# A change to a kernel

A Trainium2 kernel in raw Bass. Each change is traced through the code before it is run; then its result is given, and at the end why.

## The inputs

The reference program's inputs, by name, type and shape:

~~~text
x: float32 [64, 256, 256]
adj: int32 [64, 256, 256]
L0_gnn_W: float32 [256, 256]
L0_gnn_a: float32 [512, 1]
L0_ffn_W_in: float32 [256, 1160]
L0_ffn_conv_w: float32 [640, 4]
L0_ffn_conv_b: float32 [640]
L0_ffn_dt_bias: float32 [8]
L0_ffn_A_log: float32 [8]
L0_ffn_D: float32 [8]
L0_ffn_norm_w: float32 [512]
L0_ffn_W_out: float32 [512, 256]
L0_ffn_W_lin: float32 [256, 256]
L0_ffn_b_lin: float32 [256]
L1_gnn_adj: float32 [1]
L1_gnn_weight: float32 [4, 256, 256]
L1_gnn_bias: float32 [256]
L1_ffn_gate_w: float32 [256, 8]
L1_ffn_gate_b: float32 [8]
L1_ffn_w1: float32 [8, 256, 1024]
L1_ffn_b1: float32 [8, 1024]
L1_ffn_w2: float32 [8, 1024, 256]
L1_ffn_b2: float32 [8, 256]
~~~

## The kernel

This version passes the check below. Parts that the changes do not touch are left out, as marked.

~~~python
from contextlib import ExitStack
import concourse.bass as bass
from concourse import mybir
ALU = mybir.AluOpType
ACT = mybir.ActivationFunctionType
F32 = mybir.dt.float32
BF16 = mybir.dt.bfloat16
I32 = mybir.dt.int32
F32R = mybir.dt.float32r
AX = mybir.AxisListType
P = 128
EPS = 1e-5
NEG_BIG = -9000000000000000.0
NEG_MASK = -1e30
SLOPE = 0.2
def need(eng, sem, n):
    if isinstance(n, int) and n <= 0:
        return
    eng.wait_ge(sem, n)
class Chain:
    def __init__(self, sem, per):
        self.sem, self.per, self.n = sem, per, 0
    def start(self):
        self.n = 0
    def link(self, eng, ins, b, carrier=None):
        self.n += 1
        assert self.n <= self.per
        ins.then_inc(self.sem, 1)
        eng.wait_ge(self.sem, b * self.per + self.n)
        if carrier:
            carrier(eng)
    def end(self):
        assert self.n == self.per, self.n
def graph_mamba_moe(nc, io, out):
    x_d, xt_d, adj_d, adjt_d = io["x"], io["xT"], io["adj"], io["adjT"]
    NB, N, D = x_d.shape
    T = N // P
    DK = D // P
    DIN = io["L0_ffn_W_out"].shape[0]
    H = io["L0_ffn_D"].shape[0]
    HD = DIN // H
    XB = DIN // P
    CONVC = io["L0_ffn_conv_w"].shape[0]
    TAPS = io["L0_ffn_conv_w"].shape[1]
    NS = (CONVC - DIN) // 2
    CB = CONVC // P
    R = io["L1_gnn_weight"].shape[0]
    E = io["L1_ffn_gate_w"].shape[1]
    FB = (io["moe_dn"].shape[1] - D) // D
    FF = FB * P
    NT = NB * N
    CAP = -(-5 * NT // (4 * E))
    SLOTS = E * CAP
    TG = 2
    GROUP = TG * P
    TILES = NT // GROUP + E - 1
    TE = CAP // GROUP
    SPARE = TILES * GROUP
    RING = 4
    WUP = D // P * FF + FB
    WDN = FB * D + D
    ROW = D + 4
    assert T == 2 and DK == 2 and XB == 4 and CB == XB + 1 and H == 2 * XB and 2 * NS == P
    assert R == 4 and E == 8 and CAP % GROUP == 0 and NT % GROUP == 0 and D % P == 0 and TILES <= P and NB >= 4
    EXPO = (2, 5, 3, 4)
    TRI = N + P
    ctx = ExitStack()
    with ctx:
        ctx.enter_context(nc.allow_non_contiguous_dma(reason="a few small vectors, one value to a partition"))
        def sb(name, shape, dt=F32):
            return ctx.enter_context(nc.sbuf_tensor(name, shape, dt))
        def sem(name):
            return ctx.enter_context(nc.semaphore(name))
        bank = [ctx.enter_context(nc.psum_tensor(f"bank{i}", [P, 512], F32)) for i in range(8)]
        rows_d = nc.dram_tensor("token_rows", [NT, ROW], F32, kind="Internal").ap()
        ids_d = nc.dram_tensor("slot_ids", [SLOTS + SPARE + NT, 1], I32, kind="Internal").ap()
        identf = sb("identf", [P, P])
        identb = sb("identb", [P, P], BF16)
        onesb = sb("onesb", [P, P], BF16)
        triub = sb("triub", [P, P], BF16)
# ... lines 81 to 85 left out
        BEATS = 384
# ... lines 87 to 89 left out
        WS = D + 2
# ... lines 91 to 105 left out
        gate_b = sb("gate_b", [P, T, E])
        rev = sb("rev", [P, T, E])
        lim = sb("lim", [P, T, E])
        base = sb("base", [P, E])
        tokf = sb("tokf", [P, T])
# ... lines 111 to 114 left out
        def pair(name, dt=F32, n=D):
            return sb(name, [P, 2, n], dt)
# ... lines 117 to 126 left out
        mv = [sb(f"mv{i}", [P, T, 2]) for i in range(4)]
        ve = [sb(f"ve{i}", [P, T]) for i in range(5)]
        rstd = [sb(f"rstd{i}", [P, T]) for i in range(5)]
# ... lines 130 to 154 left out
        row = sb("row", [P, T, ROW])
        xn3, xn3T = pair("xn3"), pair("xn3T", F32, N)
        lg, lg2, ge, eq, rv = (sb(n_, [P, T, E]) for n_ in ("lg", "lg2", "ge", "eq", "rv"))
        oh = sb("oh", [P, T, E])
        ohb = sb("ohb", [P, T, E], BF16)
        cum, cumo, limo = (sb(n_, [P, T, E]) for n_ in ("cum", "cumo", "limo"))
        lmax, gsum, grec, gmax, rmax, prb, slot1, lm, kept, tr1, df, kd = (
            sb(n_, [P, T]) for n_ in
            ("lmax", "gsum", "grec", "gmax", "rmax", "prb", "slot1", "lm", "kept", "tr1", "df", "kd"))
        slot = sb("slot", [P, T], I32)
        tid = sb("tid", [P, T], I32)
# ... lines 166 to 186 left out
        def hid(f):
            return hid_all[:, f, :]
# ... lines 189 to 196 left out
        rstd_ready = [sem(f"rstd_ready{i}") for i in range(5)]
        ch1, ch1b, ch2, ch3, chr_ = (Chain(sem(n_), k_) for n_, k_ in
                                     (("dve_gat", 5), ("dve_gat_norm", 2), ("dve_mamba", 5), ("dve_rel", 2),
                                      ("dve_route", 15)))
# ... lines 201 to 216 left out
        xn3_ready, xn3_turned, xn3T_ready, gate_made, lg_ready, ge_ready, oh_ready, cum_made, base_ready = map(
            sem, ("xn3_ready", "xn3_turned", "xn3T_ready", "gate_made", "lg_ready", "ge_ready", "oh_ready", "cum_made",
                  "base_ready"))
        row_ready, slot_ready, rows_out, x3_out, ids_set, ids_out = map(
            sem, ("row_ready", "slot_ready", "rows_out", "x3_out", "ids_set", "ids_out"))
# ... lines 222 to 230 left out
        def by_tile(a):
            return a.rearrange("(t p) d -> p t d", p=P)
        def col(a):
            return a.rearrange("(h o) -> h o", o=1)
# ... lines 235 to 258 left out
        rows_v = rows_d.rearrange("(b t p) d -> b p t d", t=T, p=P)
        x3_v = out[0:NT, :].rearrange("(b t p) d -> b p t d", t=T, p=P)
        ids_v = ids_d[0:SLOTS + SPARE, :].rearrange("(r c) o -> r (c o)", c=GROUP)
        sites = [0]
        def carry(eng):
            sites[0] += 1
            beat = beats[:, sites[0] % BEATS:sites[0] % BEATS + 1]
            if eng is pool_engine[0]:
                return nc.gpsimd.tensor_tensor(beat, mhalf[:, 0:1], mhalf[:, 0:1], ALU.mult)
            else:
                nc.vector.memset(beat, 0.0)
        pool_engine = [None]
        def rounds(eng, step):
            step(0, None, None)
            step(1, 0, None)
            with eng.Fori(2, NB) as k:
                step(k, k - 1, k - 2)
            step(None, NB - 1, NB - 2)
            step(None, None, NB - 1)
        def tiles(eng, body):
            full = TILES // RING - 1
            for n in range(RING):
                body(n, n, n // 2, 0)
            with eng.Fori(1, full) as r:
                for q in range(RING):
                    body(RING * r + q, q, 2 * r + q // 2, r)
            for n in range(RING * full, TILES):
                body(n, n % RING, n // 2, n // RING)
        block = ctx.enter_context(nc.Block())
        @block.sync
        def _(sp):
            for dst, src in small:
                sp.dma_start(dst[:] if not isinstance(dst, bass.AP) else dst, src).then_inc(loads, 16)
            def step(b1_, b2_, b3_):
                if b1_ is not None:
                    need(sp, noedge_ready, b1_)
                    sp.dma_start(adj[:], adj_v[b1_]).then_inc(adj_in, 16)
                if b2_ is not None:
                    need(sp, masks_ready, b2_)
                    sp.dma_start(adjt[:], adjt_v[b2_]).then_inc(adjt_in, 16)
                if b3_ is not None:
                    sp.wait_ge(x3_ready, b3_ + 1)
                    sp.dma_start(x3_v[b3_], row[:, :, 0:D]).then_inc(x3_out, 16)
                    sp.wait_ge(row_ready, b3_ + 1)
                    sp.dma_start(rows_v[b3_], row[:]).then_inc(rows_out, 16)
            step(0, None, None)
            step(1, 0, None)
            with sp.Fori(2, NB) as k:
                step(k, k - 1, k - 2)
            step(None, NB - 1, NB - 2)
            step(None, None, NB - 1)
        @block.gpsimd
        def _(pool):
# ... lines 312 to 316 left out
            gp.memset(row[:], 0.0)
# ... lines 318 to 330 left out
            for i, part in enumerate((0, 32, 64)):
# ... lines 332 to 335 left out
                gp.affine_select(selneg[:], selneg[:], [[-1, H], [0, N]], ALU.not_equal, -1.0, base=-part,
                                 channel_multiplier=1).then_inc(built, 1)
            gp.iota(base[:], [[CAP, E]], base=0, channel_multiplier=0, allow_small_or_imprecise_dtypes=True)
            gp.iota(lim[:], [[0, T], [CAP, E]], base=CAP, channel_multiplier=0, allow_small_or_imprecise_dtypes=True)
            gp.iota(rev[:], [[0, T], [-1, E]], base=E, channel_multiplier=0, allow_small_or_imprecise_dtypes=True)
            gp.iota(tokf[:], [[P, T]], base=-N, channel_multiplier=1, allow_small_or_imprecise_dtypes=True)
# ... lines 342 to 344 left out
            gp.iota(ids_init[:], [[1, (SLOTS + SPARE) // P]], base=NT,
                    channel_multiplier=(SLOTS + SPARE) // P).then_inc(built, 1)
            pool.wait_ge(built, 5)
            pool.dma_start(ids_d[0:SLOTS + SPARE, :].rearrange("(p f) o -> p (f o)", p=P), ids_init[:]).then_inc(ids_set, 16)
            pool.wait_ge(ids_set, 16)
            def rsqrt(i, b):
                pool.wait_ge(var_ready[i], b + 1)
                gp.tensor_tensor(rstd[i][:], ve[i][:], mhalf[:], ALU.pow).then_inc(rstd_ready[i], 1)
            def edge_masks(first, last):
                for r in range(first, last):
                    ins = gp.tensor_scalar(masks[:, :, r, :], adjt[:], float(r + 1), None, ALU.is_equal)
                return ins
            def step(b1_, b2_, b3_):
                if b1_ is not None:
                    rsqrt(0, b1_)
                if b3_ is not None:
                    pool.wait_ge(part_v, b3_ + 1)
                if b2_ is not None:
                    if isinstance(b2_, int) and b2_ == 0:
                        pool.wait_ge(loads, 16 * len(small))
                        pool.dma_start(w_up[0][:], io["moe_up"][0:P, :]).then_inc(up_in[0], 16)
                        pool.dma_start(w_dn[0][:], io["moe_dn"][0:P, :]).then_inc(dn_in[0], 16)
                    pool.wait_ge(x1_ready, b2_ + 1)
                    need(pool, x2_ready, b2_)
                    for t in range(T):
                        last = gp.tensor_tensor(x1b[:, t, :], x1[:, t, :], b_lin[:], ALU.add)
                    last.then_inc(x1b_ready, 1)
                if b1_ is not None:
                    pool.wait_ge(adj_in, 16 * (b1_ + 1))
                    need(pool, e_ready, b1_)
                    carry(pool)
                    gp.tensor_scalar(noedge[:], adj[:], 0.0, NEG_BIG, ALU.is_le, ALU.mult).then_inc(noedge_ready, 1)
                if b2_ is not None:
                    pool.wait_ge(xdt_ready, 2 * b2_ + 2)
                if b3_ is not None:
                    pool.wait_ge(h_made, 4 * b3_ + 4)
                    pool.wait_ge(x2_ready, b3_ + 1)
                    need(pool, x3_ready, b3_)
                    for t in range(T):
                        last = gp.tensor_tensor(x2b[:, t, :], x2[:, t, :], b_rel[:], ALU.add)
                    last.then_inc(x2b_ready, 1)
                if b2_ is not None:
                    pool.wait_ge(adjt_in, 16 * (b2_ + 1))
                    carry(pool)
                    edge_masks(0, R - 1)
                if b3_ is not None:
                    rsqrt(3, b3_)
                if b2_ is not None:
                    edge_masks(R - 1, R).then_inc(masks_ready, 1)
                if b1_ is not None:
                    rsqrt(1, b1_)
                if b2_ is not None:
                    pool.wait_ge(y2_ready, 2 * b2_ + 2)
                    need(pool, out_made, b2_)
                    gp.tensor_tensor(y2h[:], y2[:, 0:2, :], y2[:, 2:4, :], ALU.add).then_inc(y2h_ready, 1)
                    pool.wait_ge(y2h_ready, b2_ + 1)
                    gp.tensor_tensor(y2s[:], y2h[:, 0, :], y2h[:, 1, :], ALU.add).then_inc(y2s_ready, 1)
                if b2_ is not None:
                    rsqrt(4, b2_)
                if b3_ is not None:
                    pool.wait_ge(slot_ready, b3_ + 1)
                    carry(pool)
                    for t in range(T):
                        gp.indirect_dma_start(
                            ids_d, bass.IndirectOffsetOnAxis(slot[:, t:t + 1], 0), tid[:, t:t + 1], None,
                        ).then_inc(ids_out, 16)
                if b2_ is not None:
                    rsqrt(2, b2_)
            rounds(pool, step)
            def fetch_up(n):
                gp.indirect_dma_start(
                    w_up[n % 2][:], None, io["moe_up"], bass.IndirectOffsetOnAxis(w_row[:, n:n + 1], 0),
                ).then_inc(up_in[n % 2], 16)
            def fetch_down(n):
                gp.indirect_dma_start(
                    w_dn[n % 2][:], None, io["moe_dn"], bass.IndirectOffsetOnAxis(w_row[:, n:n + 1], 0),
                ).then_inc(dn_in[n % 2], 16)
            def gather(n):
                for j in range(TG):
                    gp.indirect_dma_start(
                        xg[n % RING][:, j, :], None, rows_d, bass.IndirectOffsetOnAxis(idc[:, j, n:n + 1], 0),
                    ).then_inc(gath[n % RING], 16)
            def scatter(n):
                pool.wait_ge(yo_ready, n + 1)
                carry(pool)
                for j in range(TG):
                    gp.indirect_dma_start(
                        out, bass.IndirectOffsetOnAxis(ids[:, j, n:n + 1], 0), yo[n % 2][:, j, :], None,
                    ).then_inc(put[n % 2], 16)
            pool.wait_ge(ids_out, 16 * T * NB)
            pool.wait_ge(rowi_ready, 1)
            carry(pool)
            gp.indirect_dma_start(idr, None, ids_v, bass.IndirectOffsetOnAxis(rowi[:], 0)).then_inc(idr_in, 16)
            pool.wait_ge(rows_out, 16 * NB)
            pool.wait_ge(x3_out, 16 * NB)
            pool.wait_ge(ids_ready, 1)
# ... lines 441 to 460 left out
            for i in range(2):
                pool.wait_ge(put[i], 16 * TG * ((TILES + 1 - i) // 2))
        @block.scalar
        def _(act):
            def copy(dst, src):
                return nc.scalar.activation(dst, src, ACT.Copy)
            def tap(c, b):
                src = bank[2][:, 0:N] if c == XB else bank[3 + c // 2][:, (c % 2) * N:(c % 2 + 1) * N]
                return nc.scalar.activation(conv[:, c, :], src, ACT.Identity, bias=conv_b[:, c:c + 1],
                                            scale=conv_w[:, c, TAPS - 1:TAPS])
            act.wait_ge(loads, 16 * len(small))
            nc.scalar.activation(a_neg[:, 0:1], a_log[:], ACT.Exp).then_inc(prep_a, 1)
            def h_part(c, b):
                need(act, gy_made, b)
                act.wait_ge(h_made, 4 * b + c + 1)
                copy(hT[:, 0, 512 * c:512 * (c + 1)], bank[6 + c][:, :]).then_inc(hT_ready, 1)
            def step(b1_, b2_, b3_):
# ... lines 478 to 480 left out
                if b2_ is not None:
# ... lines 482 to 485 left out
                    act.wait_ge(dt_act, 3 * b2_ + 1)
                    nc.scalar.activation(dt_exp[:], dt_abs[:], ACT.Exp, scale=-1.0).then_inc(dt_act, 1)
                    need(act, xs_ready, b2_)
                    tap(XB, b2_).then_inc(tap_ready, 1)
# ... lines 490 to 560 left out
                if b3_ is not None:
                    act.wait_ge(xn3_turned, b3_ + 1)
                    copy(xn3T[:], bank[7][:, :]).then_inc(xn3T_ready, 1)
                if b1_ is not None:
                    act.wait_ge(xn1_turned, b1_ + 1)
# ... lines 566 to 574 left out
                if b3_ is not None:
                    act.wait_ge(lg_ready, b3_ + 1)
                    nc.scalar.activation(ge[:], lg2[:], ACT.Exp).then_inc(ge_ready, 1)
            rounds(act, step)
            def turn(n):
                for k in range(DK):
                    act.wait_ge(xg_turned, DK * n + k + 1)
                    ins = copy(xgT[:, k, :], bank[6 + k][:, 0:GROUP])
                ins.then_inc(xgT_ready, 1)
            def body(n, q, half, lap):
                act.wait_ge(up_in[q % 2], 16 * (half + 1))
                for f in range(FB):
                    act.wait_ge(up_made, FB * n + f + 1)
                    if f == 0 and not (isinstance(n, int) and n == 0):
                        need(act, down_made, TG * n)
                    nc.scalar.activation(hid(f), bank[f % 4][:, 0:GROUP], ACT.Relu,
                                         bias=b1[q % 2][:, f:f + 1]).then_inc(hid_ready, 1)
                if not (isinstance(n, int) and n == TILES - 1):
                    turn(n + 1)
# ... lines 594 to 596 left out
        def _(dve):
# ... lines 598 to 626 left out
            def deviation(i, src, chain, b):
                for t in range(T):
                    ins = v.bn_stats(stats[i][:, t, :], src[:, t, :])
                chain.link(dve, ins, b, carry)
                for t in range(T):
                    ins = v.bn_aggr(mv[i][:, t, :], stats[i][:, t, :])
                chain.link(dve, ins, b)
                v.tensor_scalar(ve[i][:], mv[i][:, :, 1], EPS, None, ALU.add).then_inc(var_ready[i], 1)
            def normalise(i, dst, src, done, b):
                dve.wait_ge(rstd_ready[i], b + 1)
                for t in range(T):
                    ins = v.tensor_scalar(dst[:, t, :], src[:, t, :], mv[i][:, t, 0:1], rstd[i][:, t:t + 1],
                                          ALU.subtract, ALU.mult)
                ins.then_inc(done, 1)
            def taps(c, b):
                src = bank[2][:, 0:N] if c == XB else bank[3 + c // 2][:, (c % 2) * N:(c % 2 + 1) * N]
                first = {XB: 0, 0: 3, 1: 6, 2: 9, 3: 12}[c]
                for k in range(1, TAPS):
                    v.scalar_tensor_tensor(conv[:, c, k:N], src[:, 0:N - k], conv_w[:, c, TAPS - 1 - k:TAPS - k],
                                           conv[:, c, k:N], ALU.mult, ALU.add).then_inc(conv_ready, 1)
                    dve.wait_ge(conv_ready, 15 * b + first + k)
            def weigh(pairs, b):
                for j in pairs:
                    dve.wait_ge(decay_ready, 8 * b + 2 * j + 2)
                    v.tensor_tensor(decay[:, 2 * j:2 * j + 2, :], decay[:, 2 * j:2 * j + 2, :],
                                    g[:, 0:TRI].unsqueeze(1).broadcast_to([P, 2, TRI]), ALU.mult).then_inc(m_ready, 1)
            def remainder(b):
                dve.wait_ge(part_a, b + 1)
                v.tensor_tensor(xp[1][:], xn2[:], xp_hi, ALU.subtract).then_inc(part_v, 1)
            def step(b1_, b2_, b3_):
                for chain in (ch1, ch1b, ch2, ch3, chr_):
# ... lines 658 to 711 left out
                if b3_ is not None:
# ... lines 713 to 720 left out
                    deviation(3, row[:, :, 0:D], chr_, b3_)
# ... lines 722 to 754 left out
                if b3_ is not None:
                    dve.wait_ge(gate_made, b3_ + 1)
                    lk = lambda ins: chr_.link(dve, ins, b3_)
                    three = lambda a: a.unsqueeze(2).broadcast_to([P, T, E])
                    lk(v.tensor_tensor(lg[:], bank[6][:, 0:T * E].rearrange("p (t e) -> p t e", t=T), gate_b[:], ALU.add))
                    lk(v.tensor_reduce(lmax[:], lg[:], AX.X, ALU.max))
                    v.tensor_tensor(lg2[:], lg[:], three(lmax[:]), ALU.subtract).then_inc(lg_ready, 1)
                    dve.wait_ge(ge_ready, b3_ + 1)
                    v.tensor_reduce(gsum[:], ge[:], AX.X, ALU.add)
                    lk(v.tensor_reduce(gmax[:], ge[:], AX.X, ALU.max))
                    v.reciprocal(grec[:], gsum[:])
                    lk(v.tensor_tensor(eq[:], ge[:], three(gmax[:]), ALU.is_equal))
                    v.tensor_tensor(prb[:], gmax[:], grec[:], ALU.mult)
                    lk(v.tensor_tensor(rv[:], eq[:], rev[:], ALU.mult))
                    lk(v.tensor_reduce(rmax[:], rv[:], AX.X, ALU.max))
                    need(dve, cum_made, b3_)
                    v.tensor_tensor(ohb[:], rev[:], three(rmax[:]), ALU.is_equal).then_inc(oh_ready, 1)
                    v.tensor_tensor(oh[:], rev[:], three(rmax[:]), ALU.is_equal)
                    need(dve, ids_out, 16 * T * b3_)
                    lk(v.tensor_scalar(tokf[:], tokf[:], float(N), None, ALU.add))
                    v.tensor_copy(tid[:], tokf[:])
                    v.tensor_scalar(tr1[:], tokf[:], float(SLOTS + SPARE + 1), None, ALU.add)
                    dve.wait_ge(cum_made, b3_ + 1)
                    v.tensor_tensor(limo[:], lim[:], oh[:], ALU.mult)
                    lk(v.tensor_tensor(cum[:], bank[7][:, 0:T * E].rearrange("p (t e) -> p t e", t=T),
                                       base[:].unsqueeze(1).broadcast_to([P, T, E]), ALU.add))
                    v.tensor_tensor(base[:], base[:], bank[7][:, T * E:T * E + E], ALU.add).then_inc(base_ready, 1)
                    lk(v.tensor_tensor(cumo[:], cum[:], oh[:], ALU.mult))
                    v.tensor_reduce(lm[:], limo[:], AX.X, ALU.add)
                    lk(v.tensor_reduce(slot1[:], cumo[:], AX.X, ALU.add))
                    v.tensor_tensor(kept[:], slot1[:], lm[:], ALU.is_le)
                    lk(v.tensor_tensor(df[:], slot1[:], tr1[:], ALU.subtract))
                    lk(v.tensor_tensor(kd[:], kept[:], df[:], ALU.mult))
                    lk(v.scalar_tensor_tensor(df[:], kd[:], -1.0, tr1[:], ALU.add, ALU.add))
                    v.tensor_copy(slot[:], df[:]).then_inc(slot_ready, 1)
                    v.tensor_copy(row[:, :, D:D + 1], mv[3][:, :, 0:1])
                    v.tensor_copy(row[:, :, D + 1], rstd[3][:])
                    v.tensor_tensor(row[:, :, D + 2], prb[:], kept[:], ALU.mult).then_inc(row_ready, 1)
                if b2_ is not None:
                    dve.wait_ge(out_made, b2_ + 1)
                    v.tensor_scalar(ve[4][:], bank[5][:, 0:T], 1.0 / DIN, EPS, ALU.mult, ALU.add).then_inc(var_ready[4], 1)
                    dve.wait_ge(rstd_ready[4], b2_ + 1)
                    dve.wait_ge(x1b_ready, b2_ + 1)
                    if b3_ is not None:
# ... lines 799 to 807 left out
            dve.wait_ge(base_ready, NB)
# ... lines 809 to 822 left out
            chp.end()
            v.tensor_scalar(owner[:], owner[:], float(E - 1), float(P), ALU.min, ALU.mult).then_inc(owner_ready, 1)
            dve.wait_ge(owner_ready, 1)
            v.tensor_scalar(w_row[:], owner[:], part_no[:], None, ALU.add).then_inc(w_row_ready, 1)
# ... lines 827 to 832 left out
            def normalise_group(n, q, lap):
                dve.wait_ge(gath[q], 16 * TG * (lap + 1))
                if not (isinstance(n, int) and n == 0):
                    dve.wait_ge(xg_turned, DK * n)
                for j in range(TG):
                    ins = v.tensor_scalar(xgn[:, j, :], xg[q][:, j, 0:D], xg[q][:, j, D:D + 1], xg[q][:, j, D + 1:D + 2],
                                          ALU.subtract, ALU.mult)
                ins.then_inc(xgn_ready, 1)
# ... lines 841 to 866 left out
        def _(pe):
# ... lines 868 to 885 left out
            def turn_pair(dst, src):
                for k in range(DK):
                    for t in range(T):
                        ins = turn(dst[:, k * N + t * P:k * N + (t + 1) * P], src[:, t, k * P:(k + 1) * P], identf[:])
                return ins
            def project(dst, first, width=P):
                for k in range(DK):
                    ins = mm(dst, w_in[:, k, first:first + width], xn1T[:, k, :], start=k == 0, stop=k == DK - 1)
                return ins
            def relate(t):
                for r in range(R):
                    for d in range(DK):
                        ins = mm(bank[6][:, t * D:(t + 1) * D], hT[:, d, r * N + t * P:r * N + (t + 1) * P],
                                 w_rel[:, r, d, :], start=r == 0 and d == 0, stop=r == R - 1 and d == DK - 1)
                return ins
# ... lines 901 to 921 left out
            def step(b1_, b2_, b3_):
# ... lines 923 to 953 left out
                if b3_ is not None:
                    pe.wait_ge(part_v, b3_ + 1)
                    pe.wait_ge(masks_ready, b3_ + 1)
                    for d in range(DK):
                        for c in range(2):
                            if d == 0:
                                need(pe, base_ready, b3_)
# ... lines 961 to 1034 left out
                if b3_ is not None:
                    pe.wait_ge(xn3T_ready, b3_ + 1)
                    for u in range(T):
                        for k in range(DK):
                            ins = mm(bank[6][:, u * E:(u + 1) * E], xn3T[:, k, u * P:(u + 1) * P],
                                     gate_w[:, k, :], start=k == 0, stop=k == DK - 1)
                    ins.then_inc(gate_made, 1)
                for t in range(T):
                    if b2_ is not None:
# ... lines 1044 to 1048 left out
                if b3_ is not None:
                    pe.wait_ge(oh_ready, b3_ + 1)
                    mm(bank[7][:, 0:E], triub[:], ohb[:, 0, :], start=True, stop=True)
                    for first in (E, 2 * E):
                        mm(bank[7][:, first:first + E], onesb[:], ohb[:, 0, :], start=True, stop=False)
                        ins = mm(bank[7][:, first:first + E], triub[:] if first == E else onesb[:], ohb[:, 1, :],
                                 start=False, stop=True)
                    ins.then_inc(cum_made, 1)
                if b2_ is not None:
                    pe.wait_ge(y2s_ready, b2_ + 1)
# ... lines 1059 to 1067 left out
            def turn_group(n):
                pe.wait_ge(xgn_ready, n + 1)
                if not (isinstance(n, int) and n == 0):
                    pe.wait_ge(xgT_ready, n)
                for k in range(DK):
                    for j in range(TG):
                        ins = turn(bank[6 + k][:, j * P:(j + 1) * P], xgn[:, j, k * P:(k + 1) * P], identf[:])
                    ins.then_inc(xg_turned, 1)
# ... lines 1076 to 1102 left out
INPUTS = ['x', 'adj', 'L0_gnn_W', 'L0_gnn_a', 'L0_ffn_W_in', 'L0_ffn_conv_w', 'L0_ffn_conv_b', 'L0_ffn_dt_bias',
          'L0_ffn_A_log', 'L0_ffn_D', 'L0_ffn_norm_w', 'L0_ffn_W_out', 'L0_ffn_W_lin', 'L0_ffn_b_lin',
          'L1_gnn_weight', 'L1_gnn_bias', 'L1_ffn_gate_w', 'L1_ffn_gate_b']
def by_partition(w, b):
    import numpy as np
    experts, rows, cols = w.shape
    w = w.reshape(experts, rows // P, P, cols).transpose(0, 2, 1, 3).reshape(experts * P, -1)
    return np.ascontiguousarray(np.concatenate([w, b.reshape(experts * P, -1)], axis=1))
def kernel(**inputs):
# ... lines 1112 to 1123 left out
    for name, a in given.items():
        arrays[f"in_{name}"] = a
        io[name] = nc.dram_tensor(f"in_{name}", a.shape, mybir.dt.from_np(a.dtype), kind="ExternalInput").ap()
# ... lines 1127 to 1129 left out
    out = nc.dram_tensor("out", (tokens + slots, d), F32, kind="ExternalOutput").ap()
# ... lines 1131 to 1134 left out
~~~

## The check

Each version is built for the chip and then run in the instruction-level simulator with its race detector on. The run must end, and the outputs must be finite and agree with the reference within bounds. A version can fail by a data race, a semaphore race, a deadlock, NaN or inf, wrong values, a read of memory that it has not written, or a refusal by the build. The simulator fills memory that was never written with NaN and refuses most reads of bytes that still belong to an earlier tile. The race detector takes semaphore waits and drains, with what follows from them, as order. Queue order serves between TensorE's matmuls and transposes, except in the row-tile case below; on another engine it does not order a compute instruction's write after an earlier compute instruction's read, whatever the distance. It also counts as data races, when nothing orders them, two engines on one PSUM bank and 32-partition quadrant, reads included; two matmuls from different row tiles of one tiling mode into one bank and quadrant; and two Pool instructions in which different Q7 cores both read or both write the same 16 partitions, the cores being counted from each operand's start partition. A wait on an engine's compute instruction covers its earlier compute instructions. Most reads of SBUF or PSUM bytes last written under another tensor's name are refused, padding included.

## Change 1, to the kernel above

~~~diff
--- before.py
+++ after.py
@@ -57,11 +57,14 @@
     TE = CAP // GROUP
     SPARE = TILES * GROUP
     RING = 4
+    GB = 4
+    GT = GB * T
+    GROUPS = NB // GB + 1
     WUP = D // P * FF + FB
     WDN = FB * D + D
     ROW = D + 4
     assert T == 2 and DK == 2 and XB == 4 and CB == XB + 1 and H == 2 * XB and 2 * NS == P
-    assert R == 4 and E == 8 and CAP % GROUP == 0 and NT % GROUP == 0 and D % P == 0 and TILES <= P and NB >= 4
+    assert R == 4 and E == 8 and CAP % GROUP == 0 and NT % GROUP == 0 and D % P == 0 and TILES <= P and NB % GB == 0 and NB >= 3 * GB
     EXPO = (2, 5, 3, 4)
     TRI = N + P
     ctx = ExitStack()
@@ -104,10 +107,10 @@
         b_rel = sb("b_rel", [P, D])
         gate_w = sb("gate_w", [P, DK, E])
         gate_b = sb("gate_b", [P, T, E])
-        rev = sb("rev", [P, T, E])
-        lim = sb("lim", [P, T, E])
+        rev = sb("rev", [P, GT, E])
+        lim = sb("lim", [P, GT, E])
         base = sb("base", [P, E])
-        tokf = sb("tokf", [P, T])
+        tokf = sb("tokf", [P, GT])
         ids_init = sb("ids_init", [P, (SLOTS + SPARE) // P], I32)
         tile_no = sb("tile_no", [P, TILES])
         part_no = sb("part_no", [P, 1])
@@ -154,15 +157,17 @@
         w_outT = hT[:, 1, :].rearrange("p (k c) -> p k c", k=DK)
         row = sb("row", [P, T, ROW])
         xn3, xn3T = pair("xn3"), pair("xn3T", F32, N)
-        lg, lg2, ge, eq, rv = (sb(n_, [P, T, E]) for n_ in ("lg", "lg2", "ge", "eq", "rv"))
-        oh = sb("oh", [P, T, E])
-        ohb = sb("ohb", [P, T, E], BF16)
-        cum, cumo, limo = (sb(n_, [P, T, E]) for n_ in ("cum", "cumo", "limo"))
+        lg, lg2, ge, eq, rv = (sb(n_, [P, GT, E]) for n_ in ("lg", "lg2", "ge", "eq", "rv"))
+        oh = sb("oh", [P, GT, E])
+        ohb = sb("ohb", [P, GT, E], BF16)
+        cum, cumo, limo = (sb(n_, [P, GT, E]) for n_ in ("cum", "cumo", "limo"))
         lmax, gsum, grec, gmax, rmax, prb, slot1, lm, kept, tr1, df, kd = (
-            sb(n_, [P, T]) for n_ in
+            sb(n_, [P, GT]) for n_ in
             ("lmax", "gsum", "grec", "gmax", "rmax", "prb", "slot1", "lm", "kept", "tr1", "df", "kd"))
-        slot = sb("slot", [P, T], I32)
-        tid = sb("tid", [P, T], I32)
+        prk = sb("prk", [P, GT, 2])
+        slot = sb("slot", [P, GT], I32)
+        tid = sb("tid", [P, GT], I32)
+        mv[3], rstd[3] = row[:, :, D:D + 2], row[:, :, D + 1]
         w_up = [sb(f"w_up_{i}", [P, WUP]) for i in range(2)]
         w_dn = [sb(f"w_dn_{i}", [P, WDN]) for i in range(2)]
         w1 = [a[:, 0:DK * FF].rearrange("p (k f) -> p k f", k=DK) for a in w_up]
@@ -195,9 +200,9 @@
         x_in, adj_in, adjt_in = map(sem, ("x_in", "adj_in", "adjt_in"))
         var_ready = [sem(f"var_ready{i}") for i in range(5)]
         rstd_ready = [sem(f"rstd_ready{i}") for i in range(5)]
-        ch1, ch1b, ch2, ch3, chr_ = (Chain(sem(n_), k_) for n_, k_ in
+        ch1, ch1b, ch2, ch3, ch4, chr_ = (Chain(sem(n_), k_) for n_, k_ in
                                      (("dve_gat", 5), ("dve_gat_norm", 2), ("dve_mamba", 5), ("dve_rel", 2),
-                                      ("dve_route", 15)))
+                                      ("dve_row", 2), ("dve_route", 13)))
         w_sum_made, w_gc_ready, xt_in, noedge_ready, wh_made, wh_ready, s12_ready, s2_made, z_ready = map(
             sem, ("w_sum_made", "w_gc_ready", "xt_in", "noedge_ready", "wh_made", "wh_ready", "s12_ready", "s2_made", "z_ready"))
         e_ready, prob_ready, prob_turned, probT_ready, hp_made, x1_ready, xn1_ready, xn1_turned, xn1T_ready = map(
@@ -214,11 +219,11 @@
         x2b_ready, masks_ready, xn2_ready, part_a, part_v, h_made, hT_ready, gy_made, x3_ready = map(
             sem, ("x2b_ready", "masks_ready", "xn2_ready", "part_a", "part_v", "h_made", "hT_ready",
                   "gy_made", "x3_ready"))
-        xn3_ready, xn3_turned, xn3T_ready, gate_made, lg_ready, ge_ready, oh_ready, cum_made, base_ready = map(
-            sem, ("xn3_ready", "xn3_turned", "xn3T_ready", "gate_made", "lg_ready", "ge_ready", "oh_ready", "cum_made",
+        xn3_ready, xn3_turned, xn3T_ready, gate_made, lg_in, lg_ready, ge_ready, oh_ready, cum_made, base_ready = map(
+            sem, ("xn3_ready", "xn3_turned", "xn3T_ready", "gate_made", "lg_in", "lg_ready", "ge_ready", "oh_ready", "cum_made",
                   "base_ready"))
-        row_ready, slot_ready, rows_out, x3_out, ids_set, ids_out = map(
-            sem, ("row_ready", "slot_ready", "rows_out", "x3_out", "ids_set", "ids_out"))
+        prk_ready, slot_ready, rows_out, prk_out, x3_out, ids_set, ids_out = map(
+            sem, ("prk_ready", "slot_ready", "rows_out", "prk_out", "x3_out", "ids_set", "ids_out"))
         up_in = [sem(f"up_in{i}") for i in range(2)]
         dn_in = [sem(f"dn_in{i}") for i in range(2)]
         gath = [sem(f"gath{i}") for i in range(RING)]
@@ -257,6 +262,8 @@
         adj_v = adj_d.rearrange("b (t p) d -> b p t d", p=P)
         adjt_v = adjt_d.rearrange("b (t p) d -> b p t d", p=P)
         rows_v = rows_d.rearrange("(b t p) d -> b p t d", t=T, p=P)
+        prk_v = rows_d.rearrange("(g t p) d -> g p t d", t=GT, p=P)
+        prk_t = rows_d.rearrange("(t p) d -> p t d", p=P)
         x3_v = out[0:NT, :].rearrange("(b t p) d -> b p t d", t=T, p=P)
         ids_v = ids_d[0:SLOTS + SPARE, :].rearrange("(r c) o -> r (c o)", c=GROUP)
         sites = [0]
@@ -269,12 +276,19 @@
                 nc.vector.memset(beat, 0.0)
         pool_engine = [None]
         def rounds(eng, step):
-            step(0, None, None)
-            step(1, 0, None)
-            with eng.Fori(2, NB) as k:
-                step(k, k - 1, k - 2)
-            step(None, NB - 1, NB - 2)
-            step(None, None, NB - 1)
+            step(0, None, None, None)
+            step(1, 0, None, None)
+            for i in range(GB):
+                step(i + 2, i + 1, i, (0, i, GB))
+            with eng.Fori(1, GROUPS - 2) as r:
+                for i in range(GB):
+                    step(GB * r + i + 2, GB * r + i + 1, GB * r + i, (r, i, GB))
+            step(NB - 2, NB - 3, NB - 4, (GROUPS - 2, 0, GB - 1))
+            step(NB - 1, NB - 2, NB - 3, (GROUPS - 2, 1, GB - 1))
+            step(None, NB - 1, NB - 2, (GROUPS - 2, 2, GB - 1))
+            step(None, None, NB - 1, (GROUPS - 1, 0, 1))
+        def routed(g):
+            return GT * g if not isinstance(g, int) else min(GT * g, NT // P if g == GROUPS else NT // P - T)
         def tiles(eng, body):
             full = TILES // RING - 1
             for n in range(RING):
@@ -289,7 +303,7 @@
         def _(sp):
             for dst, src in small:
                 sp.dma_start(dst[:] if not isinstance(dst, bass.AP) else dst, src).then_inc(loads, 16)
-            def step(b1_, b2_, b3_):
+            def step(b1_, b2_, b3_, turn_):
                 if b1_ is not None:
                     need(sp, noedge_ready, b1_)
                     sp.dma_start(adj[:], adj_v[b1_]).then_inc(adj_in, 16)
@@ -299,14 +313,17 @@
                 if b3_ is not None:
                     sp.wait_ge(x3_ready, b3_ + 1)
                     sp.dma_start(x3_v[b3_], row[:, :, 0:D]).then_inc(x3_out, 16)
-                    sp.wait_ge(row_ready, b3_ + 1)
-                    sp.dma_start(rows_v[b3_], row[:]).then_inc(rows_out, 16)
-            step(0, None, None)
-            step(1, 0, None)
-            with sp.Fori(2, NB) as k:
-                step(k, k - 1, k - 2)
-            step(None, NB - 1, NB - 2)
-            step(None, None, NB - 1)
+                    sp.wait_ge(rstd_ready[3], b3_ + 1)
+                    sp.dma_start(rows_v[b3_][:, :, 0:D + 2], row[:, :, 0:D + 2]).then_inc(rows_out, 16)
+                    g_, i, n = turn_
+                    if i == n - 1:
+                        sp.wait_ge(prk_ready, g_ + 1)
+                        if isinstance(g_, int):
+                            to = prk_t[:, routed(g_):routed(g_ + 1), D + 2:ROW]
+                        else:
+                            to = prk_v[g_][:, :, D + 2:ROW]
+                        sp.dma_start(to, prk[:, 0:n * T, :]).then_inc(prk_out, 16)
+            rounds(sp, step)
         @block.gpsimd
         def _(pool):
             gp = nc.gpsimd
@@ -314,7 +331,7 @@
             gp.memset(ones_row[:], 1.0)
             gp.memset(mhalf[:], -0.5)
             gp.memset(onesb[:], 1.0)
-            gp.memset(row[:], 0.0)
+            gp.memset(prk[:], 0.0)
             gp.memset(cs3[:], 0.0)
             for a, v in ((cpos, 1e4), (cneg, -1e4), (czero, 0.0)):
                 gp.memset(a[:], v)
@@ -336,9 +353,9 @@
                 gp.affine_select(selneg[:], selneg[:], [[-1, H], [0, N]], ALU.not_equal, -1.0, base=-part,
                                  channel_multiplier=1).then_inc(built, 1)
             gp.iota(base[:], [[CAP, E]], base=0, channel_multiplier=0, allow_small_or_imprecise_dtypes=True)
-            gp.iota(lim[:], [[0, T], [CAP, E]], base=CAP, channel_multiplier=0, allow_small_or_imprecise_dtypes=True)
-            gp.iota(rev[:], [[0, T], [-1, E]], base=E, channel_multiplier=0, allow_small_or_imprecise_dtypes=True)
-            gp.iota(tokf[:], [[P, T]], base=-N, channel_multiplier=1, allow_small_or_imprecise_dtypes=True)
+            gp.iota(lim[:], [[0, GT], [CAP, E]], base=CAP, channel_multiplier=0, allow_small_or_imprecise_dtypes=True)
+            gp.iota(rev[:], [[0, GT], [-1, E]], base=E, channel_multiplier=0, allow_small_or_imprecise_dtypes=True)
+            gp.iota(tokf[:], [[P, GT]], base=-GB * N, channel_multiplier=1, allow_small_or_imprecise_dtypes=True)
             gp.iota(tile_no[:], [[1, TILES]], base=0, channel_multiplier=0, allow_small_or_imprecise_dtypes=True)
             gp.iota(part_no[:], [[0, 1]], base=0, channel_multiplier=1, allow_small_or_imprecise_dtypes=True)
             gp.iota(steps[:], [[GROUP, TE]], base=0, channel_multiplier=0, allow_small_or_imprecise_dtypes=True)
@@ -350,13 +367,26 @@
             def rsqrt(i, b):
                 pool.wait_ge(var_ready[i], b + 1)
                 gp.tensor_tensor(rstd[i][:], ve[i][:], mhalf[:], ALU.pow).then_inc(rstd_ready[i], 1)
+            def place(g, first, last):
+                pool.wait_ge(slot_ready, g + 1)
+                carry(pool)
+                for t in range(first, last):
+                    gp.indirect_dma_start(
+                        ids_d, bass.IndirectOffsetOnAxis(slot[:, t:t + 1], 0), tid[:, t:t + 1], None,
+                    ).then_inc(ids_out, 16)
             def edge_masks(first, last):
                 for r in range(first, last):
                     ins = gp.tensor_scalar(masks[:, :, r, :], adjt[:], float(r + 1), None, ALU.is_equal)
                 return ins
-            def step(b1_, b2_, b3_):
+            def step(b1_, b2_, b3_, turn_):
                 if b1_ is not None:
                     rsqrt(0, b1_)
+                if turn_ is not None:
+                    g_, i, n = turn_
+                    if not (isinstance(g_, int) and g_ == 0):
+                        share = {GROUPS - 1: [GT - T]}.get(g_, [3, 3, 2, 0]) if isinstance(g_, int) else [3, 3, 2, 0]
+                        if share[i]:
+                            place(g_ - 1, sum(share[:i]), sum(share[:i + 1]))
                 if b3_ is not None:
                     pool.wait_ge(part_v, b3_ + 1)
                 if b2_ is not None:
@@ -401,16 +431,10 @@
                     gp.tensor_tensor(y2s[:], y2h[:, 0, :], y2h[:, 1, :], ALU.add).then_inc(y2s_ready, 1)
                 if b2_ is not None:
                     rsqrt(4, b2_)
-                if b3_ is not None:
-                    pool.wait_ge(slot_ready, b3_ + 1)
-                    carry(pool)
-                    for t in range(T):
-                        gp.indirect_dma_start(
-                            ids_d, bass.IndirectOffsetOnAxis(slot[:, t:t + 1], 0), tid[:, t:t + 1], None,
-                        ).then_inc(ids_out, 16)
                 if b2_ is not None:
                     rsqrt(2, b2_)
             rounds(pool, step)
+            place(GROUPS - 1, 0, T)
             def fetch_up(n):
                 gp.indirect_dma_start(
                     w_up[n % 2][:], None, io["moe_up"], bass.IndirectOffsetOnAxis(w_row[:, n:n + 1], 0),
@@ -436,6 +460,7 @@
             carry(pool)
             gp.indirect_dma_start(idr, None, ids_v, bass.IndirectOffsetOnAxis(rowi[:], 0)).then_inc(idr_in, 16)
             pool.wait_ge(rows_out, 16 * NB)
+            pool.wait_ge(prk_out, 16 * GROUPS)
             pool.wait_ge(x3_out, 16 * NB)
             pool.wait_ge(ids_ready, 1)
             carry(pool)
@@ -474,7 +499,7 @@
                 need(act, gy_made, b)
                 act.wait_ge(h_made, 4 * b + c + 1)
                 copy(hT[:, 0, 512 * c:512 * (c + 1)], bank[6 + c][:, :]).then_inc(hT_ready, 1)
-            def step(b1_, b2_, b3_):
+            def step(b1_, b2_, b3_, turn_):
                 if b1_ is not None:
                     act.dma_start(x[:], x_v[b1_]).then_inc(x_in, 16)
                     act.dma_start(xT[:], xt_v[b1_]).then_inc(xt_in, 16)
@@ -572,9 +597,10 @@
                         act.wait_ge(yz_ready, 2 * b2_ + 1 + u)
                         nc.scalar.activation(y2[:, 2 * u:2 * u + 2, :], y[:, 2 * u:2 * u + 2, :],
                                              ACT.Square).then_inc(y2_ready, 1)
-                if b3_ is not None:
-                    act.wait_ge(lg_ready, b3_ + 1)
-                    nc.scalar.activation(ge[:], lg2[:], ACT.Exp).then_inc(ge_ready, 1)
+                if turn_ is not None and turn_[1] == turn_[2] - 1:
+                    g_, i, n = turn_
+                    act.wait_ge(lg_ready, g_ + 1)
+                    nc.scalar.activation(ge[:, 0:n * T, :], lg2[:, 0:n * T, :], ACT.Exp).then_inc(ge_ready, 1)
             rounds(act, step)
             def turn(n):
                 for k in range(DK):
@@ -650,11 +676,48 @@
                     dve.wait_ge(decay_ready, 8 * b + 2 * j + 2)
                     v.tensor_tensor(decay[:, 2 * j:2 * j + 2, :], decay[:, 2 * j:2 * j + 2, :],
                                     g[:, 0:TRI].unsqueeze(1).broadcast_to([P, 2, TRI]), ALU.mult).then_inc(m_ready, 1)
+            def route(g, nt):
+                lk = lambda ins: chr_.link(dve, ins, g)
+                three = lambda a: a[:, 0:nt].unsqueeze(2).broadcast_to([P, nt, E])
+                head = lambda a: a[:, 0:nt, :]
+                lk(v.tensor_reduce(lmax[:, 0:nt], head(lg), AX.X, ALU.max))
+                v.tensor_tensor(head(lg2), head(lg), three(lmax), ALU.subtract).then_inc(lg_ready, 1)
+                dve.wait_ge(ge_ready, g + 1)
+                v.tensor_reduce(gsum[:, 0:nt], head(ge), AX.X, ALU.add)
+                lk(v.tensor_reduce(gmax[:, 0:nt], head(ge), AX.X, ALU.max))
+                v.reciprocal(grec[:, 0:nt], gsum[:, 0:nt])
+                lk(v.tensor_tensor(head(eq), head(ge), three(gmax), ALU.is_equal))
+                v.tensor_tensor(prb[:, 0:nt], gmax[:, 0:nt], grec[:, 0:nt], ALU.mult)
+                lk(v.tensor_tensor(head(rv), head(eq), head(rev), ALU.mult))
+                lk(v.tensor_reduce(rmax[:, 0:nt], head(rv), AX.X, ALU.max))
+                need(dve, cum_made, g)
+                v.tensor_tensor(head(ohb), head(rev), three(rmax), ALU.is_equal).then_inc(oh_ready, 1)
+                v.tensor_tensor(head(oh), head(rev), three(rmax), ALU.is_equal)
+                need(dve, ids_out, 16 * routed(g))
+                before = GB - 1 if isinstance(g, int) and g == GROUPS - 1 else GB
+                lk(v.tensor_scalar(tokf[:], tokf[:], float(before * N), None, ALU.add))
+                v.tensor_copy(tid[:], tokf[:])
+                v.tensor_scalar(tr1[:], tokf[:], float(SLOTS + SPARE + 1), None, ALU.add)
+                dve.wait_ge(cum_made, g + 1)
+                v.tensor_tensor(head(limo), head(lim), head(oh), ALU.mult)
+                lk(v.tensor_tensor(head(cum), bank[7][:, 0:nt * E].rearrange("p (t e) -> p t e", t=nt),
+                                   base[:].unsqueeze(1).broadcast_to([P, nt, E]), ALU.add))
+                v.tensor_tensor(base[:], base[:], bank[7][:, nt * E:(nt + 1) * E], ALU.add).then_inc(base_ready, 1)
+                lk(v.tensor_tensor(head(cumo), head(cum), head(oh), ALU.mult))
+                v.tensor_reduce(lm[:, 0:nt], head(limo), AX.X, ALU.add)
+                lk(v.tensor_reduce(slot1[:, 0:nt], head(cumo), AX.X, ALU.add))
+                v.tensor_tensor(kept[:, 0:nt], slot1[:, 0:nt], lm[:, 0:nt], ALU.is_le)
+                lk(v.tensor_tensor(df[:, 0:nt], slot1[:, 0:nt], tr1[:, 0:nt], ALU.subtract))
+                lk(v.tensor_tensor(kd[:, 0:nt], kept[:, 0:nt], df[:, 0:nt], ALU.mult))
+                lk(v.scalar_tensor_tensor(df[:, 0:nt], kd[:, 0:nt], -1.0, tr1[:, 0:nt], ALU.add, ALU.add))
+                v.tensor_copy(slot[:, 0:nt], df[:, 0:nt]).then_inc(slot_ready, 1)
+                need(dve, prk_out, 16 * g)
+                v.tensor_tensor(prk[:, 0:nt, 0], prb[:, 0:nt], kept[:, 0:nt], ALU.mult).then_inc(prk_ready, 1)
             def remainder(b):
                 dve.wait_ge(part_a, b + 1)
                 v.tensor_tensor(xp[1][:], xn2[:], xp_hi, ALU.subtract).then_inc(part_v, 1)
-            def step(b1_, b2_, b3_):
-                for chain in (ch1, ch1b, ch2, ch3, chr_):
+            def step(b1_, b2_, b3_, turn_):
+                for chain in (ch1, ch1b, ch2, ch3, ch4, chr_):
                     chain.start()
                 if b1_ is not None:
                     dve.wait_ge(x_in, 16 * (b1_ + 1))
@@ -718,7 +781,7 @@
                                           ALU.add)
                     ins.then_inc(x3_ready, 1)
                     dve.wait_ge(x3_ready, b3_ + 1)
-                    deviation(3, row[:, :, 0:D], chr_, b3_)
+                    deviation(3, row[:, :, 0:D], ch4, b3_)
                 if b2_ is not None:
                     weigh(range(2, 4), b2_)
                 if b1_ is not None:
@@ -754,42 +817,13 @@
                                         ALU.mult).then_inc(yz_ready, 1)
                 if b3_ is not None:
                     dve.wait_ge(gate_made, b3_ + 1)
-                    lk = lambda ins: chr_.link(dve, ins, b3_)
-                    three = lambda a: a.unsqueeze(2).broadcast_to([P, T, E])
-                    lk(v.tensor_tensor(lg[:], bank[6][:, 0:T * E].rearrange("p (t e) -> p t e", t=T), gate_b[:], ALU.add))
-                    lk(v.tensor_reduce(lmax[:], lg[:], AX.X, ALU.max))
-                    v.tensor_tensor(lg2[:], lg[:], three(lmax[:]), ALU.subtract).then_inc(lg_ready, 1)
-                    dve.wait_ge(ge_ready, b3_ + 1)
-                    v.tensor_reduce(gsum[:], ge[:], AX.X, ALU.add)
-                    lk(v.tensor_reduce(gmax[:], ge[:], AX.X, ALU.max))
-                    v.reciprocal(grec[:], gsum[:])
-                    lk(v.tensor_tensor(eq[:], ge[:], three(gmax[:]), ALU.is_equal))
-                    v.tensor_tensor(prb[:], gmax[:], grec[:], ALU.mult)
-                    lk(v.tensor_tensor(rv[:], eq[:], rev[:], ALU.mult))
-                    lk(v.tensor_reduce(rmax[:], rv[:], AX.X, ALU.max))
-                    need(dve, cum_made, b3_)
-                    v.tensor_tensor(ohb[:], rev[:], three(rmax[:]), ALU.is_equal).then_inc(oh_ready, 1)
-                    v.tensor_tensor(oh[:], rev[:], three(rmax[:]), ALU.is_equal)
-                    need(dve, ids_out, 16 * T * b3_)
-                    lk(v.tensor_scalar(tokf[:], tokf[:], float(N), None, ALU.add))
-                    v.tensor_copy(tid[:], tokf[:])
-                    v.tensor_scalar(tr1[:], tokf[:], float(SLOTS + SPARE + 1), None, ALU.add)
-                    dve.wait_ge(cum_made, b3_ + 1)
-                    v.tensor_tensor(limo[:], lim[:], oh[:], ALU.mult)
-                    lk(v.tensor_tensor(cum[:], bank[7][:, 0:T * E].rearrange("p (t e) -> p t e", t=T),
-                                       base[:].unsqueeze(1).broadcast_to([P, T, E]), ALU.add))
-                    v.tensor_tensor(base[:], base[:], bank[7][:, T * E:T * E + E], ALU.add).then_inc(base_ready, 1)
-                    lk(v.tensor_tensor(cumo[:], cum[:], oh[:], ALU.mult))
-                    v.tensor_reduce(lm[:], limo[:], AX.X, ALU.add)
-                    lk(v.tensor_reduce(slot1[:], cumo[:], AX.X, ALU.add))
-                    v.tensor_tensor(kept[:], slot1[:], lm[:], ALU.is_le)
-                    lk(v.tensor_tensor(df[:], slot1[:], tr1[:], ALU.subtract))
-                    lk(v.tensor_tensor(kd[:], kept[:], df[:], ALU.mult))
-                    lk(v.scalar_tensor_tensor(df[:], kd[:], -1.0, tr1[:], ALU.add, ALU.add))
-                    v.tensor_copy(slot[:], df[:]).then_inc(slot_ready, 1)
-                    v.tensor_copy(row[:, :, D:D + 1], mv[3][:, :, 0:1])
-                    v.tensor_copy(row[:, :, D + 1], rstd[3][:])
-                    v.tensor_tensor(row[:, :, D + 2], prb[:], kept[:], ALU.mult).then_inc(row_ready, 1)
+                    g_, i, n = turn_
+                    ins = v.tensor_tensor(lg[:, T * i:T * (i + 1), :], bank[6][:, 0:T * E].rearrange("p (t e) -> p t e", t=T),
+                                          gate_b[:], ALU.add)
+                    ins.then_inc(lg_in, 1)
+                    if i == n - 1:
+                        dve.wait_ge(lg_in, b3_ + 1)
+                        route(g_, n * T)
                 if b2_ is not None:
                     dve.wait_ge(out_made, b2_ + 1)
                     v.tensor_scalar(ve[4][:], bank[5][:, 0:T], 1.0 / DIN, EPS, ALU.mult, ALU.add).then_inc(var_ready[4], 1)
@@ -805,7 +839,7 @@
                     deviation(2, x2, ch3, b2_)
             rounds(dve, step)
             lk = lambda ins: chp.link(dve, ins, 0)
-            dve.wait_ge(base_ready, NB)
+            dve.wait_ge(base_ready, GROUPS)
             lk(v.tensor_tensor(load[:], base[:], lim[:, 0, :], ALU.subtract))
             lk(v.tensor_scalar(load[:], load[:], float(CAP), 1.0, ALU.add, ALU.max))
             lk(v.tensor_tensor(over[:], load[:].unsqueeze(2).broadcast_to([P, E, TE]),
@@ -919,7 +953,7 @@
                         ins = mm(o[:, first:first + width], cs3[:, s:s + P], selneg[:, h, 0:width], start=False,
                                  stop=True)
                     ins.then_inc(expo_made, 1)
-            def step(b1_, b2_, b3_):
+            def step(b1_, b2_, b3_, turn_):
                 if b2_ is not None:
                     pe.wait_ge(xn1T_ready, b2_ + 1)
                     need(pe, yd_ready, 2 * b2_)
@@ -957,7 +991,8 @@
                     for d in range(DK):
                         for c in range(2):
                             if d == 0:
-                                need(pe, base_ready, b3_)
+                                need(pe, lg_in, b3_)
+                                need(pe, base_ready, turn_[0])
                             else:
                                 pe.wait_ge(hT_ready, 4 * b3_ + c + 1)
                             for t in range(T):
@@ -1046,13 +1081,18 @@
                                 pe.wait_ge(yz_ready, 2 * b2_ + 1 + j // 2)
                             ins = mm(bank[4][:, t * D:(t + 1) * D], y[:, j, t * P:(t + 1) * P], w_proj[:, j, :],
                                      start=j == 0, stop=j == XB - 1)
-                if b3_ is not None:
-                    pe.wait_ge(oh_ready, b3_ + 1)
+                if turn_ is not None and turn_[1] == turn_[2] - 1:
+                    g_, i, n = turn_
+                    nt = n * T
+                    pe.wait_ge(oh_ready, g_ + 1)
                     mm(bank[7][:, 0:E], triub[:], ohb[:, 0, :], start=True, stop=True)
-                    for first in (E, 2 * E):
-                        mm(bank[7][:, first:first + E], onesb[:], ohb[:, 0, :], start=True, stop=False)
-                        ins = mm(bank[7][:, first:first + E], triub[:] if first == E else onesb[:], ohb[:, 1, :],
-                                 start=False, stop=True)
+                    mm(bank[7][:, E:(nt + 1) * E], onesb[:], ohb[:, 0:1, :].broadcast_to([P, nt, E]), start=True,
+                       stop=False, skip_group_check=True)
+                    mm(bank[7][:, E:nt * E], triub[:], ohb[:, 1:nt, :], start=False, stop=False, skip_group_check=True)
+                    for j in range(1, nt):
+                        ins = mm(bank[7][:, (j + 1) * E:(nt + 1) * E], onesb[:],
+                                 ohb[:, j:j + 1, :].broadcast_to([P, nt - j, E]), start=False, stop=j == nt - 1,
+                                 skip_group_check=True)
                     ins.then_inc(cum_made, 1)
                 if b2_ is not None:
                     pe.wait_ge(y2s_ready, b2_ + 1)
~~~

### Trace

1. The diff in order, without judgement.
- Constants: `GB = 4`, `GT = 8`, `GROUPS = NB // GB + 1`; the assert now wants `NB >= 12`.
- `rev`, `lim`, `tokf`, `lg` … `kd`, `slot` and `tid` grow from T to GT. `prk` is new. `mv[3]` and `rstd[3]` become views of `row`.
- Chains: `ch4` ("dve_row", 2) is new, and `chr_` goes from 15 to 13. Semaphores `lg_in`, `prk_ready` and `prk_out` are new; `row_ready` goes.
- `rounds` passes a fourth argument `(g, i, n)`; `routed` is new.
- SP stores `row[:, :, 0:D + 2]` after `rstd_ready[3]`, and `prk` once per group.
- Pool: the memset moves from `row` to `prk`, the iotas widen, and `place` runs a group later in shares 3, 3, 2, 0.
- ACT: `Exp` once per group.
- DVE: `route(g, nt)` once per group; `lg` is filled per block.
- PE: `need(pe, lg_in, b3_)` and `base_ready` by group; the counts matmuls cover nt tiles of bank 7.

2. Schedule of `rounds`, with NB = 12 as a sample (GROUPS = 4). Group 0 is four steps with b3 = 0..3. The Fori covers r = 1 (b3 = 4..7). Then come `(2, 0..2, 3)` with b3 = 8, 9, 10, and `(3, 0, 1)` with b3 = 11. Every block appears once as b3 and each group ends at `i == n - 1`. `routed(2)` = 16, `routed(3)` = min(24, 22) = 22, `routed(4)` = 24. These match 8 + 8 + 6 + 2 tiles.

3. Is the `place` count right? Group 1's steps place group 0 as 3 + 3 + 2 = 8. Group 2's three steps place group 1 as 3 + 3 + 2. Group 3 uses `[GT - T]` = 6 for group 2, and `place(GROUPS - 1, 0, T)` does the last 2. `need(dve, ids_out, 16 * routed(g))` therefore asks for exactly the DMAs of earlier groups, whose shares precede the end of group g on Pool. The counts agree.

4. Are `row`'s new columns safe? `bn_aggr` writes `row[:, t, D:D+2]`. `ve[3]` reads D+1 and signals `var_ready[3]`, and Pool then overwrites D+1 and signals `rstd_ready[3]`. SP's wait on that semaphore covers both writers. In the next block, `bn_aggr` over the columns the DMA reads needs `rows_out`. The earlier DMA also read `row[:]`, whose columns 0:D are rewritten each block, but the wait for it lies in the omitted lines before `x3_ready`. `normalise`'s earlier reads reach `gate_made`, which DVE waits for, through `xn3_turned` and `xn3T_ready`.

5. Does dropping the `row` memset leave unwritten bytes? The store takes only 0:D+2, all written. Columns D+2 and D+3 of `rows_d` come from `prk`; its column 1 is set by `gp.memset(prk[:], 0.0)` and its column 0 by DVE. Pool waits `prk_out >= 16 * GROUPS` before gathering. Nothing unwritten is read.

6. PSUM bank 7 on PE. The first matmul writes 0:E. The second starts at E with `start=True`, which, as the Trainium skill states, clears the written bits of the whole bank but not the data, so 0:E keeps its values. Later matmuls have `start=False` over columns E:(nt+1)*E, whose bits are set, and they add. With nt = 8 that is 72 columns. Column block t holds the prefix of tiles before t plus `triub` of tile t, and block nt holds the total. The final group, nt = 2, has `E:nt*E` = 8:16 against `ohb[:, 1:2]`, and the shapes match. Bank 6 is reread per block; `need(pe, lg_in, b3_)` holds the next write until `lg` has been formed.

7. The chain count of `chr_`. `link` does `ins.then_inc(self.sem, 1)` and then `eng.wait_ge(self.sem, b * self.per + self.n)`. The `lk` calls in `route` are: lmax 1, gmax 2, eq 3, rv 4, rmax 5, tokf 6, cum 7, cumo 8, slot1 9, df 10, kd 11, df again 12. That is twelve links, while `per` is 13.

8. Could another link exist in omitted lines? The old constant was 15. The old printed links were `deviation(3, ..., chr_)` with 2 (bn_stats and bn_aggr), and lg, lmax, gmax, eq, rv, rmax, tokf, cum, cumo, slot1, df, kd, df with 13. The sum is 15, so `assert self.n <= self.per` leaves no room for a hidden link. In the new code `deviation(3, ...)` uses `ch4`, and `lg` is signalled by `lg_in` rather than `lk`. So 15 - 2 - 1 = 12, and the constant 13 is one too large. `assert self.n <= self.per` does not catch a shortfall. The printed call to `end()` is on `chp`, and the printed end of DVE's `step` calls none; part of that body is left out.

9. By hand. Group 0: waits 0*13 + 1 .. 0*13 + 12, with the semaphore reaching 1..12, so every wait is met. At `chain.start()` only the Python counter goes to 0; the semaphore stays at 12 through the next steps. Group 1, r = 1, i = 3: the lmax reduce raises it to 13, and DVE waits for 1*13 + 1 = 14. Only DVE's own later links increment "dve_route", and they sit behind this wait in DVE's queue. No one can raise it to 14.

10. What then stops? `lg_ready` never reaches 2, so ACT waits at `act.wait_ge(lg_ready, g_ + 1)`. PE waits for `oh_ready`, and Pool and SP run dry after it. Group 1 always exists, because `NB >= 3 * GB` gives GROUPS >= 4 and the Fori from 1 to GROUPS - 2 has at least one trip.

11. Remaining places, for an earlier fault in group 0. The `lg` slices are written by DVE in four steps, and `dve.wait_ge(lg_in, b3_ + 1)` precedes lmax. `ge` is ordered by `lg_ready` and `ge_ready`. `prk` is read by SP after `prk_ready` and rewritten only after `prk_out`. `tid` and `slot` are held by `slot_ready` and `ids_out`. `tokf` starts at -4N and gains 4N, giving 0 for group 0. `ch4` has exactly 2 links per block, so its `per` of 2 agrees. No earlier fault appears.

12. Weighing: the off-by-one in `chr_` is certain on every schedule and is met in the second group's routing. A hidden `end()` on `chr_` would stop the build instead, but nothing printed shows one. The forecast is a hang, with DVE waiting for 14 on a semaphore that stays at 13.

Verdict before the run: it deadlocks (chance of passing: 3 in 100).

### Result

The version deadlocked.

~~~text
DeadlockException: Deadlock detected!
simulate(): machine quiescent with 37 timeline(s) still parked — deadlock:
  core 0 I-11125: parked on SemWait { wait: SyncWait { sync_type: semaphore, id: 187, ant_name: Some("prk_ready"), wait_mode: sem_ge_reg, wait_value: None, wait_reg: Some("SP_tmp_197") }, receive_overhead_ns: 0 }
  core 0 I-3663: parked on SemWait { wait: SyncWait { sync_type: semaphore, id: 182, ant_name: Some("lg_ready"), wait_mode: sem_ge_reg, wait_value: None, wait_reg: Some("Activation_tmp_3660") }, receive_overhead_ns: 8 }
  core 0 I-6191: parked on SemWait { wait: SyncWait { sync_type: semaphore, id: 124, ant_name: Some("dve_route"), wait_mode: sem_ge_reg, wait_value: None, wait_reg: Some("DVE_tmp_6188") }, receive_overhead_ns: 7 }
  core 0 I-707: parked on SemWait { wait: SyncWait { sync_type: semaphore, id: 113, ant_name: Some("var_ready4"), wait_mode: sem_ge_reg, wait_value: None, wait_reg: Some("Pool_tmp_606") }, receive_overhead_ns: 35 }
  core 0 I-9495: parked on SemWait { wait: SyncWait { sync_type: semaphore, id: 184, ant_name: Some("oh_ready"), wait_mode: sem_ge_reg, wait_value: None, wait_reg: Some("PE_tmp_9492") }, receive_overhead_ns: 29 }
[cut]
~~~

## Trying a fix

Steps 7 to 9 found it. The message's DVE line is parked on "dve_route": `route` makes twelve links, while `("dve_route", 13)` makes group 1 wait for 14. The `lg_ready`, `oh_ready` and `prk_ready` waits follow from it. The declared length must be 12.

~~~diff
--- before.py
+++ after.py
@@ -203,5 +203,5 @@
         ch1, ch1b, ch2, ch3, ch4, chr_ = (Chain(sem(n_), k_) for n_, k_ in
                                      (("dve_gat", 5), ("dve_gat_norm", 2), ("dve_mamba", 5), ("dve_rel", 2),
-                                      ("dve_row", 2), ("dve_route", 13)))
+                                      ("dve_row", 2), ("dve_route", 12)))
         w_sum_made, w_gc_ready, xt_in, noedge_ready, wh_made, wh_ready, s12_ready, s2_made, z_ready = map(
             sem, ("w_sum_made", "w_gc_ready", "xt_in", "noedge_ready", "wh_made", "wh_ready", "s12_ready", "s2_made", "z_ready"))
~~~

With 12, group g waits for 12g + 1 to 12g + 12, exactly what its twelve links supply, and a thirteenth link would trip the assertion while building. The patch adds no space and no semaphore. What remains is what the hang hid, the reuse of `prk`, `slot` and `tid` across groups and the shorter last groups, and, apart from the hang, the left-out wait for `rows_out` before `row` is rewritten. The printed counts for these agree, so a pass is likely. Chance of passing: 90 in 100.

The patched version passed the check.

The pass confirms that the constant alone was the fault; the patched version was not run on a chip. The patch cures it: the waits now match the twelve links, and nothing of the change is given up. The forecast's "left-out wait for `rows_out`" is a guess at left-out lines, likely but not printed. A call of `chr_.end()` after `route` would catch a shortfall while building; the patch adds none.

## Why change 1 failed

The rule comes from the code: since `assert self.n <= self.per` lets no pass make more than `per` links, `eng.wait_ge(self.sem, b * self.per + self.n)` can be met in a later pass only if every pass before it made exactly `per` links. Before the change the constant equalled the number of links, so each pass began where the one before had ended. A chip would be harmed too: the Trainium skill's page on debugging hangs names unsatisfiable semaphore waits as a cause of hangs.

The trace in hindsight. The verdict was right, and steps 7 to 9 decided it.

Step 6 is false where it says of "columns E:(nt+1)*E" that "With nt = 8 that is 72 columns": 8 to 72 is 64 columns, and 72 counts 0:E as well. Nothing rests on it.

Step 4 rested on left-out lines for the `rows_out` wait, and step 8 left open an `end()` on `chr_`. The first run settles the second: the build went through and the simulator stopped at the wait. The patched version passed with the constant alone changed, so the check found no race over `row`, though the wait itself stays unseen.

To carry over. When links are moved out of a counted chain whose waits use pass index times a fixed count, recount the links left and compare them with the constant. Carry the first wait of the second pass by hand, since an upper-bound assert and the first pass both miss a constant that is too large.
